# A change to a kernel

A Trainium2 kernel in raw Bass. Each change is traced through the code before it is run; then its result is given, and at the end why.

## The inputs

From the reference program:

~~~python
kernel_name = 'mk_gnn_resnorm_d1_gnn_r8_da2d11'
~~~

The reference program's inputs, by name, type and shape:

~~~text
x: float32 [6250, 128]
src: int32 [100000]
dst: int32 [100000]
L0_gnn_W_msg_1: float32 [128, 128]
L0_gnn_b_msg_1: float32 [128]
L0_gnn_W_msg_2: float32 [128, 128]
L0_gnn_b_msg_2: float32 [128]
L0_gnn_W_msg_3: float32 [128, 128]
L0_gnn_b_msg_3: float32 [128]
L0_gnn_W_att_1: float32 [256, 1]
L0_gnn_b_att_1: float32 [1]
L0_gnn_W_att_2: float32 [256, 1]
L0_gnn_b_att_2: float32 [1]
L0_gnn_W_att_3: float32 [256, 1]
L0_gnn_b_att_3: float32 [1]
L0_gnn_W_c1: float32 [256, 128]
L0_gnn_b_c1: float32 [128]
L0_gnn_W_c2: float32 [128, 128]
L0_gnn_b_c2: float32 [128]
~~~

## The kernel

This version passes the check below. Parts that the changes do not touch are left out, as marked.

~~~python
import itertools
import math
import numpy as np
import concourse.bass as bass
import concourse.mybir as mybir
from contextlib import ExitStack
P = 128
HEADS = 3
WIN = 48
TILES = 2
GROUP = TILES * P
ROW = P + HEADS
CHUNK = 4
COLS = CHUNK * P
DONE = float(1 << 20)
FAR = 64.0
BEYOND = 4096.0
PARTS = 3 * HEADS
SUMS = (HEADS + 1) * WIN
CELL = 32
SUMS_AT = 64
FLT_MAX = 3.4028234663852886e38
# ... lines 23 to 25 left out
HOT_WIDTHS = (6, 9, 10)
PAIRS = 2
RING = 9
# ... lines 29 to 36 stand in the diff
    n_blocks = -(-n_nodes // P)
    n_cols = n_blocks * P
    n_pad = -(-max(n_cols, n_nodes + WIN) // 32) * 32
    n_chunks = -(-n_blocks // CHUNK)
    n_groups = -(-n_edges // GROUP)
    n_rows = -(-n_groups // P)
# ... lines 43 to 53 stand in the diff
        if g < n_hot:
            return HOT_WIDTHS[g // CELL]
        share = min(1.0, (g // CELL + 1) * CELL / n_groups)
        mean = 2 * GROUP * n_nodes / n_edges * share
        return min(WIN, 4 * -(-int(mean + 12 * share + 2 + 3.99) // 4))
    def nodes_of(c):
        return min(COLS, n_nodes - c * COLS)
    def block_nodes(i):
        return min(P, n_nodes - i * P)
# ... lines 63 to 65 left out
    with ctx:
        def sb(name, shape, dt=f32):
            return ctx.enter_context(nc.sbuf_tensor(name, shape, dt))
        def sem(name):
            return ctx.enter_context(nc.semaphore(name))
        counts_flat = sb("counts", [P, hot_nodes * n_blocks], u16)
        counts = counts_flat[:, :].rearrange("p (b d) -> p b d", b=n_blocks)
# ... lines 73 to 86 stand in the diff
        w3, wc2 = rest_w[:, 0:P], rest_w[:, 3 * P:4 * P]
        wc1 = rest_w[:, P:3 * P].rearrange("p (h f) -> p h f", h=2)
        w_logit = rest_w[:, 4 * P:4 * P + 2 * HEADS]
        bc1 = rest_w[:, 4 * P + 2 * HEADS:4 * P + 2 * HEADS + 1]
# ... lines 91 to 103 stand in the diff
        less_col = sb("less_col", [P, 1])
        less_col_i = sb("less_col_i", [P, 1], i32)
        n_hot_w = HEADS * hot_nodes
        FIN = max(6 * COLS, THREE * n_hot_w)
        fin = sb("fin", [P, FIN])
# ... lines 109 to 119 left out
        HOT_RING = 2 * PAIRS * TILES
        n_lo, n_comb = HOT_RING * P // 2, HOT_RING * hot_cols // 2
        hot_lo = fin[:, 0:n_lo].bitcast(bf16).rearrange("p (j c) -> p j c", c=P)
        hot_comb = fin[:, n_lo:n_lo + n_comb].bitcast(bf16).rearrange("p (j c) -> p j c", c=hot_cols)
        at_index = n_lo + n_comb
        lo_t = fin[:, at_index:at_index + n_hot * TILES].rearrange("p (g h) -> p g h", h=TILES)
        at_index += n_hot * TILES
        comb_t = fin[:, at_index:at_index + n_hot * TILES].rearrange("p (g h) -> p g h", h=TILES)
# ... lines 128 to 134 stand in the diff
        hot_out = fin[:, FIN - n_out:FIN].rearrange("p (h k f) -> p h k f", h=HOT, k=HEADS)
        ids_i = fin[:, 0:n_ids].bitcast(i32).rearrange("p (r e) -> p r e", e=GROUP)
# ... lines 137 to 139 left out
        win_col = sb("win_col", [P, n_rows])
        wide = sb("wide", [P, n_rows])
        least = sb("least", [P, 1])
# ... lines 143 to 149 stand in the diff
            for d in dims:
                n *= d
            view = work[:, at:at + n]
            if len(dims) == 2:
                view = view.rearrange("p (a b) -> p a b", a=dims[0])
            if len(dims) == 3:
                view = view.rearrange("p (a b c) -> p a b c", a=dims[0], b=dims[1])
            if len(dims) == 4:
# ... lines 158 to 165 stand in the diff
        T_RING = 5
        x_ring, at = area(at, T_RING, COLS)
        first_w, at = area(at, 2 * P + 2)
# ... lines 169 to 175 stand in the diff
        by_pool = 9 * n_zeros // 19
        by_act = -(-(n_zeros - by_pool) // n_chunks)
# ... lines 178 to 181 left out
        s_x = [sem(f"s_x{c}") for c in range(n_chunks)]
# ... lines 183 to 185 left out
        s_cdve = sem("s_cdve")
# ... lines 187 to 192 left out
        s_pq = sem("s_pq")
# ... lines 194 to 201 stand in the diff
        def split_parts(dve, chain, blocks):
            value = per_node[:, blocks, 0:HEADS]
            for j in range(3):
                part = parts[:, blocks, j * HEADS:(j + 1) * HEADS]
                chain(dve.tensor_copy(part, value))
# ... lines 207 to 217 stand in the diff
                count[0] += 1
                instruction.then_inc(s, 1)
                eng.wait_ge(s, count[0])
            return chain
        def column(v):
            return v.rearrange("(p o) -> p o", o=1)
        with nc.Block() as block:
            @block.sync
            def _(sp):
                def load_x(c):
                    n = nodes_of(c)
                    if c >= T_RING:
                        sp.wait_ge(s_l3, c - T_RING + 1)
                    sp.dma_start(x_ring[:, c % T_RING, 0:n], x_t[:, c * COLS:c * COLS + n]).then_inc(s_x[c], 16)
                def store_rows(c):
                    n = nodes_of(c)
                    sp.wait_ge(s_row, c + 1)
                    if n == COLS:
                        to = table[c * COLS:(c + 1) * COLS, :].rearrange("(i p) f -> p i f", p=P)
                        of = rows[:, c % 2, :, :]
# ... lines 238 to 243 stand in the diff
                sp.dma_start(row_b[:, :], b_rows.partition_broadcast(P)).then_inc(s_wu, 16)
                load_x(2)
                sp.dma_start(ids_i[:, :, :], dst).then_inc(s_ids, 16)
                load_x(3)
                sp.dma_start(src_t[:, :, :], src).then_inc(s_src, 16)
                load_x(4)
                for c in range(n_chunks):
# ... lines 251 to 264 stand in the diff
                        b = min(a + by_act, n_zeros)
                        act.copy(acc_flat[:, a:b], zero_col[:, 0:1].to_broadcast([P, b - a]))
# ... lines 267 to 271 left out
                        act.activation(h1[:, c % 2, 0:n], bank[L1_BANKS[c % 2]][:, 0:n], ACT.Relu,
                                       bias=b1[:, 0:1]).then_inc(s_h1, 1)
                    if 0 <= s - 3 < n_chunks:
                        d = s - 3
                        nb, m = blocks_of(d), min(nodes_of(d), P)
# ... lines 277 to 296 stand in the diff
                    of = slice(g % P, g % P + CELL), slice(g // P, g // P + 1)
# ... lines 298 to 305 stand in the diff
                    dve.memset(wide[of], float(width_of(g)))
                    last = dve.memset(cap[of], float(hot_nodes - width_of(g)))
                chain(last)
                split_chain = chained(dve, s_split)
                for s in range(n_chunks + 2):
# ... lines 311 to 327 left out
                    if 0 <= s - 1 < n_chunks:
# ... lines 329 to 339 left out
                        dve.tensor_tensor(rows[0:m, d % 2, 0:nb, 0:P],
# ... lines 341 to 343 left out
                                          ALU.add).then_inc(s_msg, 1)
# ... lines 345 to 347 left out
            def _(pool):
                pool.memset(ident[:, :], 0.0).then_inc(s_const, 1)
# ... lines 350 to 352 left out
                pool.affine_select(out=ident[:, :], in_=ident[:, :], compare_op=ALU.not_equal, fill=1.0,
                                   base=0, pattern=[[-1, P]], channel_multiplier=1).then_inc(s_const, 1)
# ... lines 355 to 361 stand in the diff
                piece = -(-n // COUNT_PIECES)
                for at in range(0, n, piece):
# ... lines 364 to 370 stand in the diff
                            pe.wait_ge(s_wa, 16)
# ... lines 372 to 376 left out
                    if 0 <= s - 1 < n_chunks:
                        c, n = s - 1, nodes_of(s - 1)
                        pe.wait_ge(s_h1, c + 1)
                        if c >= 2:
# ... lines 381 to 395 stand in the diff
                            pe.wait_ge(s_wu, 32)
# ... lines 397 to 410 left out
        gath, at = area(0, RING, CHUNK, ROW)
# ... lines 412 to 415 left out
        wt, at = area(at, THREE, CHUNK * HEADS * WIN)
        mask, at = area(at, THREE, CHUNK * WIN)
        logit, at = area(at, TWO, CHUNK * HEADS)
        expo, at = area(at, TWO, CHUNK * HEADS)
        a_col, at = area(at, THREE, CHUNK, HEADS + 1)
        gap, at = area(at, COLS // 2)
# ... lines 422 to 439 stand in the diff
        COUNT_STEPS = -(-n_hot // PAIRS)
        HOT_AT = COUNT_STEPS + 2
        assert LEFT_END < HOT_AT
        LEFT_FREE = (LEFT_PE + 1) * PAIRS - THREE + 1
        LEFT_NEXT = (LEFT_PE + 1) * PAIRS
        LEFT_BANK = SIDE_BANKS[LEFT_NEXT % THREE]
        hot_end = HOT_AT + n_blocks + 2
        HOT_ADDED = 3
        sizes = [CHUNK] * (n_blocks // CHUNK - 1)
        rest = n_blocks - sum(sizes) - 1
        sizes += [rest - rest // 2, rest // 2, 1]
        finals = [(sum(sizes[:c]), nb) for c, nb in enumerate(sizes)]
        FINAL_EVERY, FINAL_STEPS = (4, 3), 7
        def expected_end(c):
            share = math.sqrt(min(1.0, sum(finals[c]) * P / n_nodes))
            most = share * n_edges + 6 * math.sqrt(share * (1 - share) * n_edges)
# ... lines 456 to 472 left out
        s_prep = sem("s_prep")
        s_ptr = sem("s_ptr")
        s_left = sem("s_left")
# ... lines 476 to 485 stand in the diff
        s_q = sem("s_q")
# ... lines 487 to 495 left out
        s_cadd = sem("s_cadd")
# ... lines 497 to 499 left out
        s_hr = sem("s_hr")
        s_he = sem("s_he")
        s_hw = sem("s_hw")
        s_hm = sem("s_hm")
        s_hd = sem("s_hd")
# ... lines 505 to 525 left out
        FIRST_BANK, SECOND_BANK, THIRD_BANK = SIDE_BANKS
# ... lines 527 to 690 left out
        def edge_pass(first):
            order = first_order if first else [tuple(range(g, min(g + pair, n_groups)))
                                               for g in range(0, n_groups, pair)]
            n_units = len(order)
# ... lines 695 to 704 left out
            def rows_of(i):
# ... lines 706 to 711 stand in the diff
            def by_dve(i):
                return first and HOT_AT <= i - AHEAD < HOT_AT + n_blocks
            def made_by(i, dve):
                return sum(by_dve(n) == dve for n in range(i))
            def near_used(eng, i):
                if by_dve(i):
                    eng.wait_ge(s_eq, made_by(i + 1, True))
                else:
                    eng.wait_ge(s_gap, made_by(i + 1, False))
# ... lines 721 to 725 left out
            def window_registers(eng, end=n_groups, most=lambda g: n_nodes):
                regs = {}
                def window(g):
                    if g not in regs:
                        n = min(REGS - g % REGS, end - g)
                        fresh = [eng.alloc_register(f"win{first}_{g + j}") for j in range(n)]
                        eng.load(fresh, win_row[0:1, g:g + n])
                        for j in range(n):
                            regs[g + j] = eng.snap(fresh[j], donate=True, min_val=0, max_val=most(g + j))
                    return regs.pop(g)
                return window
            with nc.Block() as block:
                @block.gpsimd
                def _(pool):
# ... lines 740 to 750 left out
                    for j in range(RING):
                        pool.wait_ge(s_gath[j], 16 * sum(n_tiles(n) for n in range(j, n_units, RING)))
                @block.sync
                def _(sp):
                    def load_near(i):
                        n = len(order[i]) * GROUP
                        if i >= NEAR:
                            near_used(sp, i - NEAR)
# ... lines 759 to 764 stand in the diff
                        m = block_nodes(b)
                        if b == 0:
                            sp.wait_ge(s_ones, 1)
                        sp.dma_start(hot_block[0:m, b % BLOCKS, 1:1 + ROW],
                                     table[b * P:b * P + m, :]).then_inc(s_hb[b % BLOCKS], 16)
                    load, store, stored = final_sp(sp)
                    sp.wait_ge(s_prep, 4)
                    sp.dma_start(near_table[:].rearrange("(r p e) -> p r e", r=n_rows, e=GROUP),
                                 dist_near[:, :, :]).then_inc(s_nt, 16)
                    if first:
                        for k in range(HEADS):
                            for h in range(HOT):
                                at = (k * HOT + h) * P
                                sp.dma_start(column(hot_table[at:at + P]), per_node[:, h, k:k + 1]).then_inc(s_hl, 16)
# ... lines 779 to 784 stand in the diff
                                     hot_table[:].partition_broadcast(P)).then_inc(s_hl, 16)
                        sp.wait_ge(s_left, 3)
                    behind = NEAR + AHEAD
# ... lines 788 to 793 stand in the diff
                        if first and at == hot_end:
                            sp.wait_ge(s_hm, n_blocks)
                            for c in range(2):
                                load(c)
                        for c, step in final_steps(at):
                            if step == FINAL_STEPS - 2 and c + 2 < len(finals):
                                load(c + 2)
                            if step == FINAL_STEPS - 1:
# ... lines 802 to 807 stand in the diff
                def _(pe):
                    even = bank[SIDE_BANKS[0]]
                    pe.wait_ge(s_prep, 2)
# ... lines 811 to 813 left out
                    pe.wait_ge(s_prep, 3)
                    for h in range(TILES):
                        for r in range(n_rows):
                            last = pe.transpose(bank[h][:, r * P:(r + 1) * P],
# ... lines 818 to 841 stand in the diff
                        sums, rows_here, w = bank[SUM_BANKS[i % THREE]], rows_of(i), width(i)
# ... lines 843 to 857 left out
                    def count_edges(step):
                        for g in range(step * PAIRS, min((step + 1) * PAIRS, n_hot)):
# ... lines 860 to 864 left out
                            for h in range(TILES):
                                t = g * TILES + h
                                pe.wait_ge(s_oh, t + 1)
                                pe.matmul(bank[SIDE_BANKS[g % THREE]][:, 0:n], hot_lo[:, t % HOT_RING, :],
                                          hot_comb[:, t % HOT_RING, 0:n], start=h == 0,
                                          stop=h == TILES - 1).then_inc(s_ct, 1)
                    def hot_edges(b):
                        m = block_nodes(b)
                        rows_here = hot_block[0:m, b % BLOCKS, 0:1 + P]
                        if b == 0:
                            pe.wait_ge(s_cadd, n_hot)
                            for h in range(HOT):
# ... lines 877 to 883 stand in the diff
                                                 hot_wt[0:m, b % THREE, k, h * P:(h + 1) * P], rows_here,
# ... lines 885 to 902 stand in the diff
                    for i in range(n_steps):
                        if i < n_units:
# ... lines 905 to 912 stand in the diff
                            pe.wait_ge(s_left, len(LEFT_STEPS))
                            if first:
                                pe.wait_ge(s_cadd, LEFT_FREE)
                            pe.transpose(bank[LEFT_BANK][0:1, 0:P], least[:, :], ident[:, :]).then_inc(s_least, 1)
# ... lines 917 to 920 left out
                        for c, step in final_steps(i):
# ... lines 922 to 928 stand in the diff
                            act.wait_ge(s_hl, 16 * (HEADS * HOT + 1))
                            act.wait_ge(s_cadd, n_hot)
                        act.wait_ge(s_hb[b % BLOCKS], 16 * (b // BLOCKS + 1))
# ... lines 932 to 951 stand in the diff
                        act.wait_ge(s_near[i % NEAR], 16 * (i // NEAR + 1))
# ... lines 953 to 958 stand in the diff
                        n = n_tiles(i) * HEADS
# ... lines 960 to 962 left out
                        act.activation(expo[:, i % TWO, 0:n], logit[:, i % TWO, 0:n], ACT.Exp).then_inc(s_exp, 1)
# ... lines 964 to 966 left out
                    for i in range(n_steps):
                        if i + 1 < n_units:
# ... lines 969 to 976 stand in the diff
                def _(dve):
                    chain = chained(dve, s_prep)
# ... lines 979 to 1003 left out
                    if first:
# ... lines 1005 to 1013 left out
                        for g in range(0, n_hot, CELL):
                            cell, w = slice(g, min(g + CELL, n_hot)), float(width_of(g))
# ... lines 1016 to 1020 left out
                    def one_hots(step):
# ... lines 1022 to 1036 stand in the diff
                        for g in range(step * PAIRS, min((step + 1) * PAIRS, n_hot)):
                            w = width_of(g)
                            start = hot_window(g)
                            dve.wait_ge(s_ct, (g + 1) * TILES)
                            if g >= 1:
                                dve.wait_ge(s_cadd, g)
# ... lines 1043 to 1064 stand in the diff
                            dve.tensor_copy(hot_out[:, h, :, :], bank[SIDE_BANKS[h]][:, 0:HEADS * (P + 1)].rearrange(
                                "p (k f) -> p k f", k=HEADS)).then_inc(s_hc, 1)
                    def add_hot(done):
                        dve.wait_ge(s_acc, done)
                        for h in range(HOT):
                            nodes = slice(h * P, (h + 1) * P)
# ... lines 1071 to 1075 left out
                            dve.tensor_tensor(sums_all[:, nodes], sums_all[:, nodes],
                                              of[SUMS_AT:SUMS_AT + HEADS + 1, HEADS * P:(HEADS + 1) * P],
                                              ALU.add).then_inc(s_ha, 1)
                        dve.wait_ge(s_ha, 2 * HOT)
                    def one_hot(i):
                        n = len(order[i])
                        if i >= THREE:
                            dve.wait_ge(s_q, i - THREE + 1)
                        dve.wait_ge(s_near[i % NEAR], 16 * (i // NEAR + 1))
                        dve.tensor_scalar(hot[0:WIN, i % THREE, 0:n * GROUP], near[:, i % NEAR, 0:n * GROUP],
# ... lines 1086 to 1091 stand in the diff
                                                     ALU.subtract)
                        elif step == 1:
# ... lines 1094 to 1147 left out
                    def add_sums(i):
                        w = width(i)
                        dve.wait_ge(s_sum, groups_to(i))
                        for j, g in enumerate(order[i]):
# ... lines 1152 to 1159 left out
                            here = sums_all[:, bass.ds(start, w)]
                            dve.tensor_tensor(here, here,
                                              of[SUMS_AT:SUMS_AT + HEADS + 1, at + HEADS * w:at + HEADS * w + w],
                                              ALU.add).then_inc(s_acc, 1)
# ... lines 1164 to 1168 left out
                    for i in range(n_steps):
                        if i + 1 < n_units:
                            logits_of(i + 1)
                            masks(i + 1)
# ... lines 1173 to 1187 stand in the diff
                            copy_hot()
                        if first and i == hot_end + 1:
# ... lines 1190 to 1195 stand in the diff
                                dve.memset(hot_block[:, :, 0:1], 1.0).then_inc(s_ones, 1)
# ... lines 1197 to 1203 left out
        edge_pass(first=True)
# ... lines 1205 to 1242 left out
    n_edges = v["src"].shape[0]
    n_groups = -(-n_edges // GROUP)
    n_rows = -(-n_groups // P)
    src = np.zeros(n_groups * GROUP, v["src"].dtype)
    src[:n_edges] = v["src"]
    dst = np.full(n_rows * P * GROUP, int(DONE), v["dst"].dtype)
# ... lines 1249 to 1263 left out
def kernel(**inputs):
# ... lines 1265 to 1272 left out
    table = nc.dram_tensor("message_table", (n, ROW), mybir.dt.float32, kind="Internal").ap()
# ... lines 1274 to 1281 stand in the diff
~~~

## The check

Each version is built for the chip and then run in the instruction-level simulator with its race detector on. The run must end, and the outputs must be finite and agree with the reference within bounds. A version can fail by a data race, a semaphore race, a deadlock, NaN or inf, wrong values, a read of memory that it has not written, or a refusal by the build. The simulator fills memory that was never written with NaN and refuses most reads of bytes that still belong to an earlier tile.

## Change 1, to the kernel above

~~~diff
--- before.py
+++ after.py
@@ -29,8 +29,9 @@
 TWO, THREE = 2, 3
 AHEAD = 3
 NEAR = 8
+Q_RING = 6
 REGS = 16
-def gnn_program(nc, x, x_t, src, dst, w_first, w_rest, b_rows, table, hot_table, near_table, out, n_edges):
+def gnn_program(nc, x, x_t, src, dst, w_first, w_rest, b_rows, table, hot_table, near_table, q_table, out, n_edges):
     f32, bf16, i32 = mybir.dt.float32, mybir.dt.bfloat16, mybir.dt.int32
     ALU, ACT, AX = mybir.AluOpType, mybir.ActivationFunctionType, mybir.AxisListType.X
     n_nodes = x.shape[0]
@@ -43,11 +44,11 @@
     full_groups = n_edges // GROUP
     tail_edges = n_edges - full_groups * GROUP
     pair = CHUNK // TILES
-    n_split = -(-(n_nodes + P) // 32) * 32
     n_hot = HOT_GROUPS
     hot_nodes = HOT * P
     assert n_hot <= min(P, full_groups) and n_hot % pair == 0
     f16, u16 = mybir.dt.float16, mybir.dt.uint16
+    assert WIN <= P
     def blocks_of(c):
         return min(CHUNK, n_blocks - c * CHUNK)
     def width_of(g):
@@ -73,14 +74,12 @@
         logits_or_x = sb("logits_or_x", [P, max(HEADS * hot_nodes, TWO * COLS)])
         hot_ld = logits_or_x[:, 0:HEADS * hot_nodes].rearrange("p (k d) -> p k d", k=HEADS)
         x_cols = logits_or_x[:, 0:TWO * COLS].rearrange("p (j n) -> p j n", j=TWO)
-        pick = sb("pick", [P, HEADS + 1])
         cap = sb("cap", [P, n_rows])
         acc = sb("acc", [P, HEADS, n_pad])
         shared = sb("shared", [P, n_pad])
-        split = shared[0:PARTS, :].bitcast(bf16)[:, 0:n_split]
         win_row = shared[32:33, 0:n_rows * P].bitcast(i32)
         sums_all = shared[SUMS_AT:SUMS_AT + HEADS + 1, :]
-        free = -(-n_split // 64) * 32
+        free = n_rows * P
         assert free + NEAR * COLS // 2 <= n_pad and n_rows * P <= free
         near = shared[0:WIN, free:free + NEAR * COLS // 2].bitcast(bf16).rearrange("p (j e) -> p j e", e=COLS)
         rest_w = sb("rest_w", [P, 4 * P + 2 * HEADS + 1])
@@ -91,13 +90,12 @@
         row_b = sb("row_b", [P, 2 * P + HEADS])
         b3_all, bc2_all, b_logit = row_b[:, 0:P], row_b[:, P:2 * P], row_b[:, 2 * P:2 * P + HEADS]
         ident = sb("ident", [P, P])
-        ident_bf = sb("ident_bf", [P, P], bf16)
         columns = sb("columns", [P, WIN])
         hot_cols = max(HOT_WIDTHS) * n_blocks
         columns_i = counts_flat[:, :].bitcast(i32)[:, 0:hot_cols]
         per_node = sb("per_node", [P, n_blocks, HEADS])
         part_rest = sb("part_rest", [P, n_blocks, HEADS])
-        parts = sb("parts", [P, n_blocks, 3 * HEADS], bf16)
+        parts = sb("parts", [P, n_blocks + 1, PARTS], bf16)
         zero_col = sb("zero_col", [P, 1])
         one_col = sb("one_col", [P, 1])
         eps_col = sb("eps_col", [P, 1])
@@ -128,7 +126,12 @@
         at_index += n_hot * TILES
         assert at_index >= n_ids
         iota16 = fin[:, at_index:at_index + hot_cols // 2].bitcast(f16)
-        assert hot_cols % 2 == 0 and at_index + hot_cols // 2 <= FIN
+        assert hot_cols % 2 == 0
+        at_index += hot_cols // 2
+        tally = fin[:, at_index:at_index + max(HOT_WIDTHS)]
+        at_index += max(HOT_WIDTHS)
+        same = fin[:, at_index:at_index + GROUP // 2].bitcast(bf16)
+        assert at_index + GROUP // 2 <= FIN
         hot_wt = fin[:, 0:THREE * n_hot_w].rearrange("p (j k d) -> p j k d", j=THREE, k=HEADS)
         n_out = HOT * HEADS * (P + 1)
         assert n_out <= FIN - 2 * 2 * COLS
@@ -143,7 +146,7 @@
         least_all = sb("least_all", [1, 1])
         late = sb("late", [1, 1])
         more = sb("more", [1, 1], i32)
-        WORK = 9272
+        WORK = 9440
         work = sb("work", [P, WORK])
         def area(at, *dims):
             n = 1
@@ -158,8 +161,6 @@
                 view = view.rearrange("p (a b c d) -> p a b c d", a=dims[0], b=dims[1], c=dims[2])
             return view, at + n
         bank = [ctx.enter_context(nc.psum_tensor(f"bank{i}", [P, 512], f32)) for i in range(8)]
-        def bank_bf(i):
-            return bank[i][:, :].bitcast(bf16)
         h1, at = area(0, 2, COLS)
         h2, at = area(at, 2, COLS)
         rows, at = area(at, 2, CHUNK, ROW)
@@ -169,7 +170,7 @@
         w1, w2 = first_w[:, 0:P], first_w[:, P:2 * P]
         b1, b2 = first_w[:, 2 * P:2 * P + 1], first_w[:, 2 * P + 1:2 * P + 2]
         assert at <= WORK
-        L1_BANKS, L2_BANKS, L3_BANK, LOGIT_BANK, PARTS_BANK = (0, 1), (2, 5), 3, 6, 7
+        L1_BANKS, L2_BANKS, L3_BANK, LOGIT_BANK = (0, 1), (2, 5), 3, 6
         assert n_hot <= P < n_groups
         acc_flat = acc[:, :, :].rearrange("p k n -> p (k n)")
         n_zeros = HEADS * n_pad
@@ -194,8 +195,7 @@
         s_row = sem("s_row")
         s_tab = [sem(f"s_tab{j}") for j in range(2)]
         s_split = sem("s_split")
-        s_pt = sem("s_pt")
-        s_pc = sem("s_pc")
+        s_qt = [sem(f"s_qt{j}") for j in range(2)]
         s_dst = sem("s_dst")
         s_counts = sem("s_counts")
         SPLIT_STEPS = 5
@@ -207,11 +207,6 @@
                 if j < 2:
                     chain(dve.tensor_tensor(part_rest[:, blocks, :], value, part, ALU.subtract))
                     value = part_rest[:, blocks, :]
-        def transpose_parts(pe, to, blocks):
-            for i in blocks:
-                at = (i - blocks[0]) * P
-                last = pe.transpose(to[0:3 * HEADS, at:at + P], parts[:, i, :], ident_bf[:, :])
-            return last
         def chained(eng, s):
             count = [0]
             def chain(instruction):
@@ -238,6 +233,12 @@
                     else:
                         to, of = table[c * COLS:n_nodes, :], rows[0:n, c % 2, 0, :]
                     sp.dma_start(to, of).then_inc(s_tab[c % 2], 16)
+                def store_parts(c):
+                    nb = blocks_of(c) + (c == n_chunks - 1)
+                    at = c * CHUNK
+                    sp.wait_ge(s_split, SPLIT_STEPS * (c + 1))
+                    sp.dma_start(q_table[at * P:(at + nb) * P, :].rearrange("(i p) q -> p i q", p=P),
+                                 parts[:, at:at + nb, :]).then_inc(s_qt[c % 2], 16)
                 load_x(0)
                 load_x(1)
                 sp.dma_start(rest_w[:, :], w_rest).then_inc(s_wu, 16)
@@ -251,14 +252,16 @@
                     if c + T_RING < n_chunks:
                         load_x(c + T_RING)
                     store_rows(c)
+                    store_parts(c)
                 for j in range(2):
                     sp.wait_ge(s_tab[j], 16 * len(range(j, n_chunks, 2)))
+                    sp.wait_ge(s_qt[j], 16 * len(range(j, n_chunks, 2)))
                 sp.wait_ge(s_src, 16)
             @block.scalar
             def _(act):
                 act.dma_start(first_w[:, :], w_first).then_inc(s_wa, 16)
                 act.wait_ge(s_const, 3)
-                for s in range(n_chunks + 4):
+                for s in range(n_chunks + 3):
                     if s < n_chunks:
                         c, n = s, nodes_of(s)
                         a = by_pool + c * by_act
@@ -277,20 +280,14 @@
                         act.wait_ge(s_msg, d + 1)
                         act.activation(rows[0:m, d % 2, 0:nb, 0:P], rows[0:m, d % 2, 0:nb, 0:P],
                                        ACT.Relu).then_inc(s_row, 1)
-                    if 0 <= s - 4:
-                        d, n = s - 4, blocks_of(s - 4) * P
-                        act.wait_ge(s_pt, d + 1)
-                        act.copy(split[:, d * COLS:d * COLS + n],
-                                 bank_bf(PARTS_BANK)[0:3 * HEADS, 0:n]).then_inc(s_pc, 1)
             @block.vector
             def _(dve):
                 chain = chained(dve, s_cdve)
                 dve.wait_ge(s_const, 5)
-                chain(dve.tensor_copy(ident_bf[:, :], ident[:, :]))
                 chain(dve.tensor_copy(less_col[:, :], less_col_i[:, :]))
                 chain(dve.tensor_copy(columns[:, :], columns_i[:, 0:WIN]))
                 dve.tensor_copy(iota16[:, :], columns_i[:, :]).then_inc(s_counts, 1)
-                dve.memset(split[:, n_cols:n_split], 0.0)
+                dve.memset(parts[:, n_blocks, :], 0.0)
                 dve.memset(one_col[:, :], 1.0)
                 dve.memset(eps_col[:, :], EPS)
                 for g in range(0, n_rows * P, CELL):
@@ -298,8 +295,6 @@
                     colder = max(g, min(n_hot, g + CELL - 1))
                     dve.memset(wide[of], float(width_of(min(colder, n_groups - 1))))
                     dve.memset(cap[of], float(n_nodes))
-                dve.memset(pick[:, 0:HEADS], 0.0)
-                dve.memset(pick[:, HEADS:HEADS + 1], 1.0)
                 chain(dve.memset(per_node[:, :, :], 0.0))
                 for g in range(0, n_hot, CELL):
                     of = slice(g, min(g + CELL, n_hot)), slice(0, 1)
@@ -355,7 +350,7 @@
                 pool.iota(columns_i[:, :], pattern=[[1, hot_cols]], base=0,
                           channel_multiplier=0).then_inc(s_const, 1)
                 pool.wait_ge(s_counts, 1)
-                pool.wait_ge(s_cdve, 3)
+                pool.wait_ge(s_cdve, 2)
                 pool.memset(acc_flat[:, 0:by_pool], 0.0)
                 zeros = counts_flat[:, :].bitcast(f32)
                 n = hot_nodes * n_blocks // 2
@@ -364,7 +359,7 @@
                     pool.memset(zeros[:, at:min(at + piece, n)], 0.0)
             @block.tensor
             def _(pe):
-                for s in range(n_chunks + 4):
+                for s in range(n_chunks + 2):
                     if s < n_chunks:
                         c, n = s, nodes_of(s)
                         if c == 0:
@@ -381,15 +376,6 @@
                             pe.wait_ge(s_h2, c - 1)
                         pe.matmul(bank[L2_BANKS[c % 2]][:, 0:n], w2[:, :], h1[:, c % 2, 0:n],
                                   start=True, stop=True).then_inc(s_l2, 1)
-                    if 0 <= s - 4:
-                        c = s - 4
-                        if c == 0:
-                            pe.wait_ge(s_cdve, 1)
-                        pe.wait_ge(s_split, SPLIT_STEPS * (c + 1))
-                        if c >= 1:
-                            pe.wait_ge(s_pc, c)
-                        transpose_parts(pe, bank_bf(PARTS_BANK),
-                                        range(c * CHUNK, c * CHUNK + blocks_of(c))).then_inc(s_pt, 1)
                     if 0 <= s - 2 < n_chunks:
                         c = s - 2
                         if c == 0:
@@ -422,18 +408,20 @@
         gap = gap.bitcast(bf16)
         hot, at = area(at, THREE * COLS // 2)
         hot = hot.bitcast(bf16).rearrange("p (j e) -> p j e", j=THREE)
-        q_win, at = area(at, THREE * TILES * PARTS // 2)
-        q_win = q_win.bitcast(bf16).rearrange("p (j q) -> p j q", j=THREE)
+        q_win, at = area(at, Q_RING * TILES * PARTS // 2)
+        q_win = q_win.bitcast(bf16).rearrange("p (j q) -> p j q", j=Q_RING)
+        most = max(HOT_WIDTHS)
+        start_hot, at = area(at, (hot_nodes + most) // 2)
+        start_hot = start_hot.bitcast(bf16)
+        tally_rows, at = area(at, most * (HEADS + 1) // 2)
+        tally_rows = tally_rows.bitcast(bf16).rearrange("p (j k) -> p j k", k=HEADS + 1)
         hit, at2 = area(at, n_rows, GROUP)
         assert at2 <= WORK
         at_free = at
-        hot_deg, at = area(at, hot_nodes)
-        deg_part, at = area(at, hot_nodes // 2)
-        deg_part = deg_part.bitcast(u16)
         BLOCKS = 4
         hot_block, at = area(at, BLOCKS, 1 + ROW)
         assert at <= WORK
-        LOGITS_BANK, SUM_BANKS, Q_BANK, SIDE_BANKS = 1, (0, 2, 3), 4, (5, 6, 7)
+        LOGITS_BANK, SUM_BANKS, EXP_BANK, SIDE_BANKS = 1, (0, 2, 3), 4, (5, 6, 7)
         assert HOT * P <= HEADS * P and (HEADS + 1) * P <= 512
         first_order = [tuple(range(g, min(g + pair, n_groups))) for g in range(n_hot, n_groups, pair)]
         LEFT_STEPS, LEFT_PE, LEFT_END = (0, 1, 2, 3), 4, 5
@@ -476,10 +464,9 @@
         s_least = sem("s_least")
         s_gath = [sem(f"s_gath{j}") for j in range(RING)]
         s_fill = sem("s_fill")
-        s_bc = sem("s_bc")
         s_nt = sem("s_nt")
         s_near = [sem(f"s_near{j}") for j in range(NEAR)]
-        s_qw = sem("s_qw")
+        s_qw = [sem(f"s_qw{j}") for j in range(Q_RING)]
         s_gap = sem("s_gap")
         s_hot = sem("s_hot")
         s_eq = sem("s_eq")
@@ -706,6 +693,8 @@
                 return gath[:, i % RING, :, :]
             def rows_landed(eng, i):
                 eng.wait_ge(s_gath[i % RING], 16 * sum(n_tiles(n) for n in range(i % RING, i + 1, RING)))
+            def q_landed(eng, i):
+                eng.wait_ge(s_qw[i % Q_RING], 16 * sum(len(order[n]) for n in range(i % Q_RING, i + 1, Q_RING)))
             def final_steps(i):
                 return [(c, i - at) for c, at in enumerate(final_at) if first and 0 <= i - at < FINAL_STEPS]
             n_steps = max(n_units, final_at[-1] + FINAL_STEPS) if first else n_units
@@ -759,6 +748,13 @@
                         at = order[i][0] * GROUP
                         sp.dma_start(near[:, i % NEAR, 0:n],
                                      near_table[at:at + n].partition_broadcast(WIN)).then_inc(s_near[i % NEAR], 16)
+                    window = window_registers(sp)
+                    def load_q(i):
+                        if i >= Q_RING:
+                            sp.wait_ge(s_q, i - Q_RING + 1)
+                        for j, g in enumerate(order[i]):
+                            sp.dma_start(q_win[0:WIN, i % Q_RING, j * PARTS:(j + 1) * PARTS],
+                                         q_table[bass.ds(window(g), WIN), :]).then_inc(s_qw[i % Q_RING], 16)
                     def load_block(b):
                         if b >= BLOCKS:
                             sp.wait_ge(s_hm, b - BLOCKS + 1)
@@ -779,6 +775,10 @@
                     sp.wait_ge(s_nt, 16)
                     for i in range(NEAR):
                         load_near(i)
+                        if i == 0:
+                            sp.wait_ge(s_prep, 5)
+                        if i < Q_RING - 2:
+                            load_q(i)
                     if first:
                         sp.wait_ge(s_hl, 16 * HEADS * HOT)
                         sp.dma_start(hot_ld[:, :, :].rearrange("p k d -> p (k d)"),
@@ -788,6 +788,8 @@
                     for i in range(NEAR, n_steps + behind):
                         if i < n_units:
                             load_near(i)
+                        if i - NEAR + Q_RING - 2 < n_units:
+                            load_q(i - NEAR + Q_RING - 2)
                         at = i - behind
                         if first and 0 <= at - HOT_AT + 2 < n_blocks:
                             load_block(at - HOT_AT + 2)
@@ -802,6 +804,8 @@
                                 store(c)
                     for j in range(NEAR):
                         sp.wait_ge(s_near[j], 16 * len(range(j, n_units, NEAR)))
+                    for j in range(Q_RING):
+                        q_landed(sp, n_units - 1 - (n_units - 1 - j) % Q_RING)
                     if first:
                         stored()
                 @block.tensor
@@ -818,24 +822,15 @@
                                                 dist[:, r, h * P:(h + 1) * P], ident[:, :])
                         last.then_inc(s_ptr, 1)
                     pe.wait_ge(s_prep, 5 + TILES)
-                    window = window_registers(pe)
-                    def window_parts(i):
-                        if i >= 1:
-                            pe.wait_ge(s_qw, i)
-                        for j, g in enumerate(order[i]):
-                            last = pe.matmul(bank[Q_BANK][:, j * PARTS:(j + 1) * PARTS],
-                                             split[:, bass.ds(window(g), P)], ident_bf[0:PARTS, 0:PARTS],
-                                             start=True, stop=True)
-                        last.then_inc(s_bc, 1)
                     def edge_q(i):
-                        pe.wait_ge(s_qw, i + 1)
+                        q_landed(pe, i)
                         one_hot_ready(pe, i)
                         if i >= 1:
                             pe.wait_ge(s_qs, i)
                         for t in range(n_tiles(i)):
                             last = pe.matmul(bank[LOGITS_BANK][:, t * PARTS:(t + 1) * PARTS],
                                              hot[0:WIN, i % THREE, t * P:(t + 1) * P],
-                                             q_win[0:WIN, i % THREE, t // TILES * PARTS:(t // TILES + 1) * PARTS],
+                                             q_win[0:WIN, i % Q_RING, t // TILES * PARTS:(t // TILES + 1) * PARTS],
                                              start=True, stop=True)
                         last.then_inc(s_q, 1)
                     def add_edges(i):
@@ -877,7 +872,7 @@
                                 pe.matmul(bank[SIDE_BANKS[h]][:, 0:HEADS * (P + 1)], zero_col[:, 0:1].to_broadcast([P, P]),
                                           zero_col[:, 0:1].to_broadcast([P, HEADS * (P + 1)]), start=True, stop=False)
                         pe.wait_ge(s_hb[b % BLOCKS], 16 * (b // BLOCKS + 1))
-                        pe.wait_ge(s_hw, b + 1)
+                        pe.wait_ge(s_hw, HEADS * (b + 1))
                         for h in range(HOT):
                             for k in range(HEADS):
                                 last = pe.matmul(bank[SIDE_BANKS[h]][:, k * (P + 1):(k + 1) * (P + 1)],
@@ -885,18 +880,19 @@
                                                  start=False, stop=b == n_blocks - 1 and k == HEADS - 1)
                         last.then_inc(s_hm, 1)
                     def turn_hot():
-                        pe.wait_ge(s_hd, n_blocks)
+                        pe.wait_ge(s_hd, 3)
                         for h in range(HOT):
                             pe.wait_ge(s_hc, h + 1)
-                            to, nodes = bank[SIDE_BANKS[h]], slice(h * P, (h + 1) * P)
+                            to = bank[SIDE_BANKS[h]]
                             for k in range(HEADS):
                                 pe.transpose(to[:, k * P:(k + 1) * P], hot_out[:, h, k, 1:1 + P], ident[:, :])
                             sums = to[SUMS_AT:SUMS_AT + HEADS + 1, HEADS * P:(HEADS + 1) * P]
-                            pe.matmul(sums, pick[:, :], hot_deg[:, nodes], start=True, stop=False)
+                            for d in range(most):
+                                at = most - d + h * P
+                                pe.matmul(sums, tally_rows[0:n_hot, d, :], start_hot[0:n_hot, at:at + P],
+                                          start=d == 0, stop=False)
                             pe.matmul(sums[0:HEADS, :], hot_out[:, h, :, 0], ident[:, :], start=False,
                                       stop=True).then_inc(s_hp, 1)
-                    for i in range(AHEAD + 1):
-                        window_parts(i)
                     edge_q(0)
                     edge_q(1)
                     pe.wait_ge(s_fill, 1)
@@ -905,8 +901,6 @@
                             add_edges(i)
                         if i + 2 < n_units:
                             edge_q(i + 2)
-                        if i + AHEAD + 1 < n_units:
-                            window_parts(i + AHEAD + 1)
                         if first and i < COUNT_STEPS:
                             count_edges(i)
                         if i == LEFT_PE:
@@ -922,7 +916,7 @@
                             final_pe(pe, c, step, groups_to(ready[c]))
                 @block.scalar
                 def _(act):
-                    def hot_exps(b):
+                    def hot_logits(b):
                         m = block_nodes(b)
                         here = hot_wt[0:m, b % THREE, :, :]
                         if b == 0:
@@ -932,20 +926,19 @@
                         if b >= THREE:
                             act.wait_ge(s_hm, b - THREE + 1)
                         for k in range(HEADS):
-                            last = act.activation(here[:, k, :], hot_ld[0:m, k, :], ACT.Relu,
-                                                  bias=hot_block[0:m, b % BLOCKS, 1 + P + k:2 + P + k])
-                        last.then_inc(s_hr, 1)
-                        act.wait_ge(s_hr, b + 1)
-                        flat = here.rearrange("p k d -> p (k d)")
-                        act.activation(flat, flat, ACT.Exp).then_inc(s_he, 1)
+                            act.activation(here[:, k, :], hot_ld[0:m, k, :], ACT.Relu,
+                                           bias=hot_block[0:m, b % BLOCKS, 1 + P + k:2 + P + k]).then_inc(s_hr, 1)
+                    def hot_exp(b, k):
+                        m, n = block_nodes(b), HEADS * b + k
+                        act.wait_ge(s_hr, n + 1)
+                        if n >= 1:
+                            act.wait_ge(s_hw, n)
+                        act.activation(bank[EXP_BANK][0:m, 0:hot_nodes], hot_wt[0:m, b % THREE, k, :],
+                                       ACT.Exp).then_inc(s_he, 1)
                     def one_hot(i):
-                        n = len(order[i])
-                        act.wait_ge(s_bc, i + 1)
-                        if i >= THREE:
-                            act.wait_ge(s_q, i - THREE + 1)
-                        act.copy(q_win[0:WIN, i % THREE, 0:n * PARTS], bank[Q_BANK][0:WIN, 0:n * PARTS]).then_inc(s_qw, 1)
                         if by_dve(i):
                             return
+                        n = len(order[i])
                         before = made_by(i, False)
                         if before:
                             act.wait_ge(s_hot, before)
@@ -953,6 +946,8 @@
                         act.activation(gap[0:WIN, 0:n * GROUP], near[:, i % NEAR, 0:n * GROUP], ACT.Abs,
                                        bias=less_col[0:WIN, 0:1]).then_inc(s_gap, 1)
                         act.wait_ge(s_gap, before + 1)
+                        if i >= THREE:
+                            act.wait_ge(s_q, i - THREE + 1)
                         act.activation(hot[0:WIN, i % THREE, 0:n * GROUP], gap[0:WIN, 0:n * GROUP], ACT.Relu,
                                        bias=one_col[0:WIN, 0:1], scale=-1.0).then_inc(s_hot, 1)
                     def exps(i):
@@ -969,8 +964,14 @@
                             exps(i + 1)
                         if i + AHEAD < n_units:
                             one_hot(i + AHEAD)
+                        if first and 0 <= i - HOT_AT - 1 < n_blocks:
+                            hot_exp(i - HOT_AT - 1, 1)
                         if first and 0 <= i - HOT_AT < n_blocks:
-                            hot_exps(i - HOT_AT)
+                            hot_logits(i - HOT_AT)
+                        if first and 0 <= i - HOT_AT - 1 < n_blocks:
+                            hot_exp(i - HOT_AT - 1, 2)
+                        if first and 0 <= i - HOT_AT < n_blocks:
+                            hot_exp(i - HOT_AT, 0)
                         for c, step in final_steps(i):
                             final_act(act, c, step)
                 @block.vector
@@ -1022,15 +1023,12 @@
                         if step >= 2:
                             dve.wait_ge(s_ct, (step - 1) * PAIRS * TILES)
                         groups = range(step * PAIRS, min((step + 1) * PAIRS, n_hot))
-                        n = len(groups) * TILES
-                        at = groups[0] * TILES % HOT_RING
-                        dve.tensor_tensor(hot_lo[:, at:at + n, :], iota16[:, 0:P].unsqueeze(1).to_broadcast([P, n, P]),
-                                          lo_t[:, groups[0]:groups[-1] + 1, :].rearrange("p g h -> p (g h)").unsqueeze(
-                                              2).to_broadcast([P, n, P]), ALU.is_equal)
                         for g in groups:
                             n = width_of(g) * n_blocks
                             for h in range(TILES):
                                 t = g * TILES + h
+                                dve.tensor_scalar(hot_lo[:, t % HOT_RING, :], iota16[:, 0:P],
+                                                  lo_t[:, g, h:h + 1], None, ALU.is_equal)
                                 dve.tensor_scalar(hot_comb[:, t % HOT_RING, 0:n], iota16[:, 0:n],
                                                   comb_t[:, g, h:h + 1], None, ALU.is_equal).then_inc(s_oh, 1)
                     def add_counts(step):
@@ -1043,22 +1041,27 @@
                             here = counts[:, :, bass.ds(start, w)]
                             dve.tensor_tensor(here, here, bank[SIDE_BANKS[g % THREE]][:, 0:w * n_blocks].rearrange(
                                 "p (b d) -> p b d", d=w), ALU.add).then_inc(s_cadd, 1)
-                    def hot_degrees(b):
-                        if b == 0:
-                            dve.wait_ge(s_cadd, n_hot)
-                            last = dve.tensor_copy(deg_part[:, :], counts[:, b, :])
-                        else:
-                            dve.wait_ge(s_hd, b)
-                            to = hot_deg if b == n_blocks - 1 else deg_part
-                            last = dve.tensor_tensor(to[:, :], deg_part[:, :], counts[:, b, :], ALU.add)
+                    def tally_hot():
+                        dve.memset(tally[:, :], 0.0)
+                        dve.memset(tally_rows[:, :, :], 0.0)
+                        dve.memset(start_hot[:, 0:most], 0.0)
+                        dve.tensor_scalar(start_hot[0:n_hot, most:most + hot_nodes], iota16[0:n_hot, 0:hot_nodes],
+                                          win_col[0:n_hot, 0:1], None, ALU.is_equal).then_inc(s_hd, 1)
+                        dve.wait_ge(s_left, 1)
+                        dve.wait_ge(s_hd, 1)
+                        for g in range(0, n_hot, CELL):
+                            for d in range(width_of(g)):
+                                cell = slice(g, min(g + CELL, n_hot))
+                                last = dve.tensor_scalar(same[cell, :], hit[cell, 0, :], float(d), None,
+                                                         ALU.is_equal, ALU.add, accum_out=tally[cell, d:d + 1])
                         last.then_inc(s_hd, 1)
-                    def hot_weights(b):
-                        m = block_nodes(b)
-                        here = hot_wt[0:m, b % THREE, :, :]
-                        dve.wait_ge(s_he, b + 1)
-                        dve.scalar_tensor_tensor(here, here, FLT_MAX,
-                                                 counts[0:m, b, :].unsqueeze(1).to_broadcast([m, HEADS, hot_nodes]),
-                                                 ALU.min, ALU.mult).then_inc(s_hw, 1)
+                        dve.wait_ge(s_hd, 2)
+                        dve.tensor_copy(tally_rows[0:n_hot, :, HEADS], tally[0:n_hot, :]).then_inc(s_hd, 1)
+                    def hot_weights(b, k):
+                        m, n = block_nodes(b), HEADS * b + k
+                        dve.wait_ge(s_he, n + 1)
+                        dve.scalar_tensor_tensor(hot_wt[0:m, b % THREE, k, :], bank[EXP_BANK][0:m, 0:hot_nodes],
+                                                 FLT_MAX, counts[0:m, b, :], ALU.min, ALU.mult).then_inc(s_hw, 1)
                     def copy_hot():
                         dve.wait_ge(s_hm, n_blocks)
                         for h in range(HOT):
@@ -1086,6 +1089,8 @@
                                           less_col[0:WIN, 0:1], 0.0, ALU.add, ALU.is_equal).then_inc(s_eq, 1)
                     def left(step):
                         dve.wait_ge(s_left, step)
+                        if first and step == 1:
+                            dve.wait_ge(s_hd, 3)
                         if step == 0:
                             last = dve.tensor_tensor(hit[:, :, :], dst_left[:, :, :],
                                                      win_col[:, :].unsqueeze(2).to_broadcast([P, n_rows, GROUP]),
@@ -1173,15 +1178,19 @@
                             weights(i + 1)
                         if first and i + 1 < COUNT_STEPS:
                             one_hots(i + 1)
+                        hot_step = first and 0 <= i - HOT_AT - 1 < n_blocks
+                        if hot_step:
+                            hot_weights(i - HOT_AT - 1, 0)
                         if i + AHEAD < n_units and by_dve(i + AHEAD):
                             one_hot(i + AHEAD)
-                        if first and 0 <= i - HOT_AT - 1 < n_blocks:
-                            hot_weights(i - HOT_AT - 1)
-                            hot_degrees(i - HOT_AT - 1)
+                        if hot_step:
+                            hot_weights(i - HOT_AT - 1, 1)
                         for c, step in final_steps(i):
                             final_dve(dve, c, step)
                         if 1 <= i <= n_units:
                             add_sums(i - 1)
+                        if hot_step:
+                            hot_weights(i - HOT_AT - 1, 2)
                         if first and 0 <= i - 1 < COUNT_STEPS:
                             add_counts(i - 1)
                         if first and i == hot_end:
@@ -1190,6 +1199,8 @@
                             add_hot(groups_to(i - 1))
                         if i in LEFT_STEPS:
                             left(LEFT_STEPS.index(i))
+                        if first and i == LEFT_STEPS[0]:
+                            tally_hot()
                         if i == LEFT_END:
                             another_pass()
                             if first:
@@ -1274,8 +1285,9 @@
     hot_table = nc.dram_tensor("hot_logits", (HEADS * HOT * P,), mybir.dt.float32, kind="Internal").ap()
     n_near = -(-inputs["src"].shape[0] // (GROUP * P)) * GROUP * P
     near_table = nc.dram_tensor("near_nodes", (n_near,), mybir.dt.bfloat16, kind="Internal").ap()
+    q_table = nc.dram_tensor("logit_parts", ((-(-n // P) + 1) * P, PARTS), mybir.dt.bfloat16, kind="Internal").ap()
     out = nc.dram_tensor("out", (n, d), mybir.dt.float32, kind="ExternalOutput").ap()
     gnn_program(nc, a["x"], a["x_t"], a["src"], a["dst"], a["w_first"], a["w_rest"], a["b_rows"], table, hot_table,
-                near_table, out, inputs["src"].shape[0])
+                near_table, q_table, out, inputs["src"].shape[0])
     r = run_bass_kernel_spmd(nc, [arrays], core_ids=[0])
     return r.results[0]["out"]
~~~

### Trace

1. Hunks in order.
- `Q_RING = 6` and `q_table` are added; `n_split`, `split`, `pick`, `ident_bf`, `bank_bf` and `transpose_parts` are removed; `parts` gains a block; `free = n_rows * P`.
- `fin` gains `tally` and `same`; `WORK` goes from 9272 to 9440.
- `s_pt`, `s_pc` and `s_bc` go; `s_qt` (2) is added as a list and `s_qw` (6) becomes one.
- SP gains `store_parts`; ACT and PE lose their `s - 4` stages; the Pool wait on `s_cdve` drops to 2.
- `q_win` gets six slots; `start_hot` and `tally_rows` appear; `hot_deg` and `deg_part` go; bank 4 becomes `EXP_BANK`.
- SP gains window registers and `load_q`; PE loses `window_parts`.
- `hot_exps` splits into `hot_logits` and `hot_exp`, with `hot_weights(b, k)` per head.
- `hot_lo` is built per tile; `tally_hot` replaces `hot_degrees`; `turn_hot` multiplies tallies.

2. `store_parts`. `split_parts` makes three copies and two subtractions, matching `SPLIT_STEPS = 5`. The wait `SPLIT_STEPS * (c + 1)` covers chunk c. The extra zero block comes from a DVE memset issued ahead of every split, and DVE is strict FIFO, so the last chunk's wait covers it. Rows past `n_nodes` come from `per_node`, which was memset. `q_table` has (n_blocks+1)*128 rows; the last store takes `blocks_of(c) + 1` blocks and fills it exactly. SP ends the block waiting on both `s_qt` totals, so later reads follow landed writes.

3. Could SP stall on `s_split` and starve the x loads? At c, `load_x(c + T_RING)` was issued before the stores. The split of chunk c needs stages at about s = c+2, so chunks only up to c+2. No cycle. ACT's `n_chunks + 3` still reaches `s - 3 = n_chunks - 1`; PE's `n_chunks + 2` still reaches `s - 2`.

4. `s_cdve`: the chain is now `less_col` = 1, `columns` = 2, and `iota16` raises `s_counts`. Pool waits for 2 and for `s_counts`, so `columns_i` has been read before the zeros overwrite it. Any other numeric wait on `s_cdve` would lie in left-out lines.

5. `shared`: `win_row` takes columns 0 to n_rows*P on partition 32 and `near` starts at that column. They do not overlap, and `sums_all` sits on partitions 64 to 67.

6. Work area: q_win grows 27 words; with HOT = 2, start_hot is 133 and tally_rows 20. `WORK` grows 168, against 180 here. Old slack depends on lines 412 to 415 and `HOT`, so the total cannot be formed; the asserts check it. `tally` and `same` have their own assert against `FIN`.

7. `load_q`. Slots 0 to 3 are loaded in the prologue; the loop loads `i - 4` from i = 8. For i >= 6 it waits `s_q >= i - 5`, that is, edge_q(i-6), the previous reader of the slot. That reader had waited for the slot's full count, so generations never share partial counts. Two units in slot 0, two groups each, give 64 at unit 6. Full totals are the only waits, as the Trainium skill's page on DMA requires. The closing index `n_units - 1 - (n_units - 1 - j) % Q_RING` is congruent to j.

8. Is the window row ready? SP waits `s_prep` 5. PE formerly waited 5 + TILES, but it also needed banks 0 and 1 emptied after the transposes. Which chain step writes `win_row` is left out; the explicit wait for 5, beyond the 4 SP already had, fits its being step 5. Bounds: start at most n_nodes, plus 48, stays below (n_blocks+1)*128.

9. Does `sp.wait_ge(s_left, 3)` deadlock, since only units 0 to 3 are loaded by then? `left(2)` runs on DVE at i = 2. Before it come logits_of(3), fed by edge_q(3) at PE step 1; weights(3); one_hots(3), needing `s_ct` 8 from count_edges(1); add_sums(1); and add_counts(1). All belong to PE step 1. PE step 2's edge_q(4) is not needed. Exactly four units suffice.

10. Steady state: edge_q(j) needs load_q(j) at SP loop j+4, which waits on near use j-4 and edge_q(j-6). Both are earlier. load_block and the finals lag by `behind` = 11, when q up to at+7 has been issued. No cycle.

11. ACT `one_hot`: the `s_q` wait moved in front of the write to `hot`. `gap` reuse still waits on `s_hot`. The removed copy's waits guarded `q_win` and bank 4; its `s_q` wait guarded `hot` too.

12. Bank 4. Expo n waits `s_hr >= n+1` and `s_hw >= n`; weights n wait `s_he >= n+1`. So ACT write and DVE read alternate strictly, n = 0, 1, 2 for block 0. At ACT step H+b: exp(b-1,1), logits(b), exp(b-1,2), exp(b,0). DVE step H+b does weights(b-1,0), (b-1,1), (b-1,2). exp(b-1,1) needs weights(b-1,0), whose exp ran one step earlier; exp(b,0) needs weights(b-1,2). Between them DVE's one_hot(i+3) needs edge_q(i), and add_sums(i-1) needs PE step i-1; neither needs later ACT work. For the last block, the `i - HOT_AT - 1` conditions give it its trailing step.

13. Operands: ACT writes fp32 to PSUM; the DVE instruction has one PSUM tensor and one SBUF tensor, and the output is SBUF. hot_edges waits `HEADS * (b + 1)`. Slot b%3 is rewritten after `s_hm >= b-2`.

14. `tally_hot`: `s_hd` 1 follows the memsets and `start_hot`; 2 the counts; 3 the copy. It waits `s_left` 1, so `hit` holds dst minus window, and `left(1)` waits `s_hd` 3 before changing it. `hot_block`, overlaying `hit`, is memset at LEFT_END. Tallies reach at most 256, exact in bf16. Columns past a group's width remain zero. `accum_out` is an fp32 column on the same partitions.

15. `turn_hot`: column `most - d + h*P + j` is one where h*P + j = start + d, the right node. The maximum index is `most + hot_nodes - 1`. The zero columns of `tally_rows` leave the first three rows for the last matmul. `start=d == 0` clears bits only; the transposed data stays.

16. `hot_lo` per tile precedes `hot_comb`, whose `s_oh` increment covers both on the FIFO; the `s_ct` wait still guards the ring. Names such as `s_bc` have no printed user left. Restarting `s_qw` in pass two rests on unseen reset lines that likewise must serve `s_near`.

17. No printed fault is found. The riskiest new access is SP's dynamic read of `q_table` into `q_win`, closed by `sp.wait_ge(s_prep, 5)` and `sp.wait_ge(s_q, i - Q_RING + 1)`. Residual risk lies in the work-area assert and the unseen prep order. The forecast is a pass.

Verdict before the run: it passes the check (chance of passing: 77 in 100).

### Result

The version failed with a data race.

~~~text
RaceCondition: Single-core race (core 0)
WRITE(fin) without proper synchronization with prior op WRITE(fin) which is DVE instruction #243, but this WRITE is only synchronized with DVE instructions through #242.
Prior Instruction I-10803 : DVE TensorScalarPtr wait:S[s_hd]>=1 out=[dt.bfloat16@fin_set+6206:[[6912, 32], [1, 256]], dt.float32@fin_set+3093:[[3456, 32], [1, 1]]] in=[dt.float32@work_set+8411:[[9440, 32], [1, 256]], 0] op0=AluOpType.is_equal reverse0=False op1=AluOpType.add reverse1=False apply_transpose=False is_tensor_scalar_addr=False is_scalar_tensor_tensor=False is_tensor_tensor_scan=False negate_second_output=False 
Current Instruction I-10804 : DVE TensorScalarPtr out=[dt.bfloat16@fin_set+6206:[[6912, 32], [1, 256]], dt.float32@fin_set+3094:[[3456, 32], [1, 1]]] in=[dt.float32@work_set+8411:[[9440, 32], [1, 256]], 1] op0=AluOpType.is_equal reverse0=False op1=AluOpType.add reverse1=False apply_transpose=False is_tensor_scalar_addr=False is_scalar_tensor_tensor=False is_tensor_tensor_scan=False negate_second_output=False 
~~~

## Trying a fix

The message names two DVE writes to `fin_set`: prior I-10803, instruction #243, and current I-10804, synchronized only through #242. Both write `same` at bf16 offset 6206, 32 partitions by 256 elements. Their sums differ, columns 3093 and 3094, that is `tally` 0 and 1; their compared constants are 0 and 1. So `d` 0 and 1 of one cell in `tally_hot` reuse the scratch output. `dve.wait_ge(s_hd, 1)` precedes the loop, and only its last instruction increments `s_hd`. The added loop set this off. A completion wait is needed between every two writes. `chained(dve, s_hd)` supplies it without more scratch columns. Since that adds counts, the waits for 3 in `turn_hot` and `left` must become the new total, or they would pass too early.

~~~diff
--- before.py
+++ after.py
@@ -412,4 +412,5 @@
         q_win = q_win.bitcast(bf16).rearrange("p (j q) -> p j q", j=Q_RING)
         most = max(HOT_WIDTHS)
+        TALLY_STEPS = 2 + sum(width_of(g) for g in range(0, n_hot, CELL))
         start_hot, at = area(at, (hot_nodes + most) // 2)
         start_hot = start_hot.bitcast(bf16)
@@ -881,5 +882,5 @@
                         last.then_inc(s_hm, 1)
                     def turn_hot():
-                        pe.wait_ge(s_hd, 3)
+                        pe.wait_ge(s_hd, TALLY_STEPS)
                         for h in range(HOT):
                             pe.wait_ge(s_hc, h + 1)
@@ -1043,19 +1044,19 @@
                                 "p (b d) -> p b d", d=w), ALU.add).then_inc(s_cadd, 1)
                     def tally_hot():
+                        chain_tally = chained(dve, s_hd)
                         dve.memset(tally[:, :], 0.0)
                         dve.memset(tally_rows[:, :, :], 0.0)
                         dve.memset(start_hot[:, 0:most], 0.0)
-                        dve.tensor_scalar(start_hot[0:n_hot, most:most + hot_nodes], iota16[0:n_hot, 0:hot_nodes],
-                                          win_col[0:n_hot, 0:1], None, ALU.is_equal).then_inc(s_hd, 1)
+                        chain_tally(dve.tensor_scalar(start_hot[0:n_hot, most:most + hot_nodes],
+                                                      iota16[0:n_hot, 0:hot_nodes],
+                                                      win_col[0:n_hot, 0:1], None, ALU.is_equal))
                         dve.wait_ge(s_left, 1)
-                        dve.wait_ge(s_hd, 1)
                         for g in range(0, n_hot, CELL):
                             for d in range(width_of(g)):
                                 cell = slice(g, min(g + CELL, n_hot))
-                                last = dve.tensor_scalar(same[cell, :], hit[cell, 0, :], float(d), None,
-                                                         ALU.is_equal, ALU.add, accum_out=tally[cell, d:d + 1])
-                        last.then_inc(s_hd, 1)
-                        dve.wait_ge(s_hd, 2)
-                        dve.tensor_copy(tally_rows[0:n_hot, :, HEADS], tally[0:n_hot, :]).then_inc(s_hd, 1)
+                                chain_tally(dve.tensor_scalar(same[cell, :], hit[cell, 0, :], float(d), None,
+                                                              ALU.is_equal, ALU.add,
+                                                              accum_out=tally[cell, d:d + 1]))
+                        chain_tally(dve.tensor_copy(tally_rows[0:n_hot, :, HEADS], tally[0:n_hot, :]))
                     def hot_weights(b, k):
                         m, n = block_nodes(b), HEADS * b + k
@@ -1091,5 +1092,5 @@
                         dve.wait_ge(s_left, step)
                         if first and step == 1:
-                            dve.wait_ge(s_hd, 3)
+                            dve.wait_ge(s_hd, TALLY_STEPS)
                         if step == 0:
                             last = dve.tensor_tensor(hit[:, :, :], dst_left[:, :, :],
~~~

Each write of `same` now waits for the one before it. `TALLY_STEPS` counts `start_hot`, one step per cell and column, and the final copy, so both later readers still wait for everything. The waits inside the chain concern DVE alone and close no cycle. The new risk is a wait on `s_hd` in a left-out line; beyond it, the first race may hide a fault in the new head-by-head exponentials or table loads. A pass is more likely than not. Chance of passing: 76 in 100.

The patched version passed the check.

The run confirms that the chained order satisfies the race detector and that the new totals end in a pass; the patched version was not run on a chip. For the check the patch cures the fault with real waits. The waits between the writes of `same` answer the detector alone; the result on a chip did not need them. The chain also waits from one cell to the next, where the writes of `same` lie on different partitions. So the try's "between every two writes" asks too much: only the writes of one cell share bytes. A separate scratch slice per `d` would not fit: 353 of `fin`'s 3456 columns remain from `same` onward, and each slice takes 128.

## Why change 1 failed

The deciding rule comes from the message: to this detector, queue order on DVE does not order overlapping writes. Before the change, `hot_degrees` reused `deg_part` too, but `dve.wait_ge(s_hd, b)` stood before each reuse.

For this pair a chip should be unharmed (not run): no printed line reads the contents of `same`, and the sums go to disjoint columns. The Trainium skill's VectorE page makes same-engine read-after-write unsafe, but this pair writes twice into discarded bytes.

On a chip. Only the checker objects to this; by the code and the pages no harm to the result on a chip follows (not run).

The trace in hindsight. Step 14 went wrong. It checked that "`accum_out` is an fp32 column on the same partitions" and counted `s_hd` 1, 2 and 3, but never examined the other output, `same[cell, :]`. In effect it took in-order issue to suffice inside the `d` loop. The printed loop shows a destination without `d`, with `last.then_inc(s_hd, 1)` outside both loops. The kernel's own `chained` helper, which waits after each operation passed to it, pointed the same way.

Step 6 is also wrong: "with HOT = 2". The message gives `fin` a row of 3456, which is `THREE * HEADS * HOT * P` with HOT = 3. So `start_hot` takes (384 + 10) / 2 = 197 words, and the growth is 27 + 197 + 20 = 244, not 180. The build still fitted: `hit` starts at 8411, leaving 1029 words of 9440.

To carry over. When a change adds a loop of same-engine operations with `accum_out`, list both outputs of each. On DVE, a scratch result reused at the same bytes needs a wait or an explicit drain between iterations to satisfy this race detector, even if nothing reads it.
